# A change to a kernel

A Trainium2 kernel in raw Bass. Each change is traced through the code before it is run; then its result is given, and at the end why.

## The inputs

The reference program's inputs, by name, type and shape:

~~~text
L0_attn_x: float32 [2, 1024, 256]
L0_attn_norm_w: float32 [256]
L0_attn_norm_b: float32 [256]
L0_attn_x_proj_w: float32 [256, 256]
L0_attn_dt_proj_w: float32 [256, 128]
L0_attn_dt_proj_b: float32 [256]
L0_attn_A_log: float32 [256, 64]
L0_attn_D_param: float32 [256]
L0_attn_out_proj_w: float32 [256, 256]
L0_ffn_gate_w: float32 [64, 256]
L0_ffn_gate_bias: float32 [64]
L0_ffn_w_up_shared: float32 [256, 512]
L0_ffn_w_down_shared: float32 [512, 256]
L0_ffn_w1_experts: float32 [64, 256, 128]
L0_ffn_w2_experts: float32 [64, 128, 256]
~~~

## The kernel

This version passes the check below. Parts that the changes do not touch are left out, as marked.

~~~python
import numpy as np
import concourse.bass as bass
from concourse import mybir
from contextlib import ExitStack
P = 128
T = 2048
NBATCH = 2
L = T // NBATCH
D = 256
N = 64
RANK = 128
PERIOD = 64
EXPERTS, TOPK, GROUPS, TOPG = 64, 6, 8, 4
INTER, SHARED = 128, 512
SCALE = 2.5
EPS = 1e-5
BIG = 1e30
TT = T // P
BLK = 8
CH = D // BLK
PAIRS = CH // 2
SL = NBATCH * PAIRS
GRP = 8
PRE = 1
NPRE = PRE * SL
LATE = (BLK - 1) * SL + 7
COMB = 9
MBUF = 3
NPAIR = 80
SLOTS = SL // 2 * (BLK - 1 - PRE)
REST = 8
FIRST = 2
DEFER = 0
NMT = 2 * NPAIR
NXT = NMT
DLEAD, GLEAD, ULEAD = 2, 4, 3
SUB = 4
NPK = 4
NGS = 4
GSLEAD = 8
YPART = {1: (0, 6), 3: (6, 11), 5: (11, 16)}
assert LATE == (BLK - 1) * SL + GSLEAD - 1 and NMT >= (T * TOPK + EXPERTS * (P - 1)) // P
PARTS = 3
ROWS = PARTS * 2 * SUB
RING = 12
def state_space_and_experts(nc, x, xprojT, dtT, vecs, A_l, outT, gateT, gbias, w_up, w_down, w_exp, out):
    f32, bf16 = mybir.dt.float32, mybir.dt.bfloat16
    i32, u32 = mybir.dt.int32, mybir.dt.uint32
    ALU, ACT, AX = mybir.AluOpType, mybir.ActivationFunctionType, mybir.AxisListType
    ctx = ExitStack()
    with ctx:
        def sb(name, shape, dt=f32):
            return ctx.enter_context(nc.sbuf_tensor(name, shape, dt))
        def sem(name):
            return ctx.enter_context(nc.semaphore(name))
        pk_d = nc.dram_tensor("pk_d", (NBATCH * D // (2 * SUB), P, 512), bf16, kind="Internal").ap()
        xg_d = nc.dram_tensor("xg_d", (NXT * P, D), f32, kind="Internal").ap()
        xs_d = nc.dram_tensor("xs_d", (T, D), f32, kind="Internal").ap()
        yg_d = nc.dram_tensor("yg_d", (NMT * P, D), f32, kind="Internal").ap()
        g_d = nc.dram_tensor("g_d", (D, NBATCH, L), f32, kind="Internal").ap()
        ys_d = nc.dram_tensor("ys_d", (D, NBATCH, L), f32, kind="Internal").ap()
        map_d = nc.dram_tensor("map_d", (2 * P, 1), u32, kind="Internal").ap()
        X = sb("X", [P, TT, D])
        XN = sb("XN", [P, TT, D])
        xnT = sb("xnT", [P, 2, T])
        vec = sb("vec", [P, 2, 4])
        wn = sb("wn", [P, TT, TOPK])
        slot = sb("slot", [P, TOPK, TT], i32)
        emap = sb("emap", [1, 2 * P], u32)
        ident = sb("ident", [P, P])
# ... lines 71 to 73 left out
        CB = sb("CB", [P, NBATCH, PERIOD, 32])
        H = sb("H", [P, 2 * GRP, L])
        U = sb("U", [P, 4, L])
        GS = sb("GS", [P, 2, L])
        PK = sb("PK", [P, NPK, 512], bf16)
        sel = sb("sel", [P, SUB, P], bf16)
        YS = sb("YS", [P, 2, P])
        XG = sb("XG", [P, MBUF, 2, D])
        WE = sb("WE", [P, MBUF, 2, 2 * INTER + D])
        W1 = WE[:, :, :, 0:2 * INTER].rearrange("p a u (k i) -> p a u k i", k=2)
        W2 = WE[:, :, :, 2 * INTER:]
        XT = sb("XT", [P, 2, 2, P])
        RL = sb("RL", [P, 2, P])
        AS = sb("AS", [P, 2, P])
        YO = sb("YO", [P, MBUF, 2, D])
        ps = ctx.enter_context(nc.psum_tensor("ps", [P, 8, 512], f32))
# ... lines 90 to 101 left out
        prt = [flat(H[:, 9:10, :]), YO[:, 0:2, :, :].rearrange("p m u d -> p (m u d)").bitcast(bf16)
               .rearrange("p (a t) -> p a t", t=L)]
        gslot = [X[:, 4 * n:4 * n + 4, :].rearrange("p a d -> p (a d)") for n in range(NGS)]
        wup = WE[:, 0, :, :]
        wdn = WE[:, 1, :, :].rearrange("p u (k m) -> p (u k) m", k=2)
        hid = [WE[:, 2, 0, :], WE[:, 2, 1, :], XG[:, 0, :, :].rearrange("p u d -> p (u d)"),
               XG[:, 1, :, :].rearrange("p u d -> p (u d)")]
        shared_out = [RL[:, :, :].rearrange("p u t -> p (u t)"), AS[:, :, :].rearrange("p u t -> p (u t)"),
                      XG[:, 2, 0, :], XG[:, 2, 1, :]]
        wo = sb("wo", [P, 2, D])
        dwo = sb("dwo", [P, 2, D])
        yT = X[:, :, :].rearrange("p a d -> p (a d)").rearrange("p (h b t) -> p h b t", h=2, b=NBATCH)
        sc = U[:, 2, :]
        scb = U[:, 0, :]
        ra = U[:, 1, :]
        rb = H[:, 7, :]
        OH = [H[:, 8 + k // 2, k % 2 * 512:(k % 2 + 1) * 512].bitcast(bf16) for k in range(TOPK)]
        pos = H[:, 11, :]
        tot = H[:, 12, :]
# ... lines 121 to 142 left out
        x_again = sem("x_again")
# ... lines 144 to 149 left out
        consts = sem("consts")
# ... lines 151 to 186 left out
        slots_ready = sem("slots_ready")
# ... lines 188 to 205 left out
        moe_out = sem("moe_out")
        dwo_ready = sem("dwo_ready")
        y_turned = sem("y_turned")
        up_mm = sem("up_mm")
        up_relu = sem("up_relu")
        up_sq = sem("up_sq")
        fin_mm = sem("fin_mm")
        fin_free = sem("fin_free")
        comb = sem("comb")
        out_ready = sem("out_ready")
        s_acur = [sem(f"decay_rates_loaded{b}") for b in range(2)]
        s_pk = [sem(f"parts_loaded{n}") for n in range(NPK)]
        s_gs = [sem(f"g_rows_loaded{n}") for n in range(NGS)]
        g_stored = sem("g_stored")
        g_copied = sem("g_copied")
        ga_bcast = sem("ga_bcast")
        s_we = [sem(f"experts_loaded{b}") for b in range(MBUF)]
        sel_ready = sem("sel_ready")
        s_ys = [sem(f"y_stored{b}") for b in range(2)]
        s_mx = [sem(f"moe_loaded{b}") for b in range(MBUF)]
        s_mo = [sem(f"moe_stored{b}") for b in range(MBUF)]
        s_y = [sem(f"y_{k}_loaded") for k in ("first_half", "second_half", "last_block", "last_groups")]
        s_g = [sem(f"rows_gathered{b}") for b in range(RING)]
        s_os = [sem(f"out_stored{b}") for b in range(2)]
        def row(n):
            return WE[:, n % RING // 4, n % 4 // 2, n % 2 * D:(n % 2 + 1) * D]
        def at_least_0(value):
            return max(value, 0) if isinstance(value, int) else value
        def vector_tile(i):
            return i < NPRE or i >= LATE or i % 4 == 3
        def on_gpsimd(it, c):
            return not vector_tile(it * SL + c) if isinstance(it, int) else c % 4 != 3
        def by_gpsimd(it, c):
            if isinstance(it, int):
                return sum(not vector_tile(i) for i in range(it * SL + c))
            return (it - PRE) * (SL // 4 * 3) + c // 4 * 3 + min(c % 4, 3)
        def by_vector(it, c):
            if isinstance(it, int):
                return sum(vector_tile(i) for i in range(it * SL + c))
            return NPRE + (it - PRE) * (SL // 4) + c // 4
        def by_dma(it, c):
            if isinstance(it, int):
                return sum(not vector_tile(i) and i % 2 == 0 for i in range(it * SL + c))
            return (it - PRE) * (SL // 2) + (c + 1) // 2
        def by_act(it, c):
            if isinstance(it, int):
                return sum(not vector_tile(i) and i % 4 == 1 for i in range(it * SL + c))
            return (it - PRE) * (SL // 4) + (c + 2) // 4
        def dma_slot(c):
            return c // 2 % NGS
        def act_slot(c):
            return c // 4 % 2
        def g_rows_dma(it, c):
            return on_gpsimd(it, c) and c % 2 == 0
        def g_copy_act(it, c):
            return on_gpsimd(it, c) and c % 4 == 1
        def two_g(it, c):
            return isinstance(it, int) and (it * SL + c < NPRE or it * SL + c >= LATE)
        def half_g(it, c):
            return not two_g(it, c) and not on_gpsimd(it, c)
        def a_tile(c):
            return ps[:, 2 * (c % 2):2 * (c % 2) + 2, :].rearrange("p a c -> p (a c)")
        def copy_step(i, k):
            return {(NPRE + 1, 0): 28, (NPRE + 1, 1): 29, (NPRE + 5, 0): 30}.get((i, k), i - 8 + 2 * k)
        def copies(it, s):
            n = it * SL + s if isinstance(it, int) else 3 * SL + s
            return [(k, i - n + s) for i in range(n, n + 10) for k in range(2)
                    if NPRE <= i < LATE and i % 4 == 1 and copy_step(i, k) == n]
        def beyond(it, c):
            return isinstance(it, int) and it * SL + c >= BLK * SL
        PAIR_SLOT = [n for n in range(FIRST, SLOTS - 2) if (n - FIRST) % REST != REST - 1][:NPAIR]
        assert len(PAIR_SLOT) == NPAIR
        def pair_in(n):
            return PAIR_SLOT.index(n) if n in PAIR_SLOT else None
        def pairs_until(n):
            return sum(a <= n for a in PAIR_SLOT)
        block = ctx.enter_context(nc.Block())
        JOBS = ([(kind, 2 * g + h, who) for g in range(4) for kind, who in (("xn2T", "dve"), ("xnT", "act")) for h in range(2)]
                + [("dpre", q, "act") for q in range(3)] + [("dt", q, "dve") for q in range(2)]
                + [("dpre", 3, "act")] + [("dt", q, "dve") for q in range(2, 4)]
                + [("logit", q, "act") for q in range(2)] + [("B", q, "act") for q in range(4)]
                + [("C", q, "dve") for q in range(2)]
                + [("prefix", q, "act") for q in range(4)] + [("dt", q, "dve") for q in range(4, 8)])
        JN = {(k, q): n for n, (k, q, _) in enumerate(JOBS)}
        def bank_user(n):
            return n - 8 if n < 36 else n - 4
        def job_bank(n):
            return n % 8 if n < 36 else n - 36
        assert JN["prefix", 0] == 32 and JN["dt", 4] == 36 and [job_bank(JN["B", q]) for q in (2, 3)] == [4, 5]
        SH_FIRST, SH_LAST = 12, 26
        def shared_bank(step):
            return 4 + step % 2 if step < SH_LAST else 6
        def evac_no(n):
            return sum(1 for _, _, c in JOBS[:n + 1] if c == JOBS[n][2])
        @block.sync
        def _(sp):
# ... lines 302 to 316 left out
            def store_zeros(first, last):
                for c in range(first, last):
                    sp.dma_start(zr[:, 8 * c:8 * c + 8, :], zeros).then_inc(zeros_stored, 16)
# ... lines 320 to 325 left out
            def load_rates(block_no, b):
                sp.dma_start(Acur[:, b, :], Aneg[:, bass.ds(block_no * PAIRS, PAIRS)]).then_inc(s_acur[b], 16)
            def load_sub(block_no, q):
                sub = q // (PAIRS // SUB) * (D // (2 * SUB)) + q % (PAIRS // SUB)
                sp.dma_start(PK[:, q % NPK, :],
                             pk_d[bass.ds(block_no * (PAIRS // SUB) + sub, 1)].rearrange("s (c r) t -> (s r) c t", r=16))\
                    .then_inc(s_pk[q % NPK], 16)
            def load_g(block_no, c):
                b, pair = c // PAIRS % NBATCH, c % PAIRS
                for d2 in (1, 0):
                    sp.dma_start(gslot[dma_slot(c)][d2 * N:(d2 + 1) * N, :],
                                 g_d[bass.ds(block_no * CH + 2 * pair + d2, 1), b, :].broadcast_to((N, L)))\
                        .then_inc(s_gs[dma_slot(c)], 16)
            def store_parts(q, kind, split):
                h, b = q // 2, q % 2
                sp.wait_ge(split, q + 1)
                for a in range(PARTS):
                    src = prt[q % 2][:, kind, :] if a == 2 else prt3[q % 2][:, 2 * kind + a, :]
                    dst = pk_d.rearrange("s (c k f a) t -> (s c) k f a t", k=2, f=2, a=4)
                    c0 = b * D + h * P
                    sp.dma_start(dst[c0:c0 + P, kind, :, a], src.rearrange("p (f t) -> p f t", f=2))\
                        .then_inc(parts_stored, 16)
                if kind == 1:
                    sp.dma_start(g_d[h * P:(h + 1) * P, b, :], l_t[q % 2]).then_inc(g_stored, 16)
# ... lines 350 to 373 left out
            def load_inputs(p):
                sp.dma_start(XG[:, p % MBUF, :, :],
                             xg_d[p * 2 * P:(p + 1) * 2 * P, :].rearrange("(u p) d -> p u d", p=P))\
                    .then_inc(s_mx[p % MBUF], 16)
            def experts_of(p):
                return [sp.value_load(emap[0:1, bass.ds(p * 2 + u, 1)], min_val=0, max_val=EXPERTS - 1)
                        for u in range(2)]
            def load_weights(es, p):
                for u in range(2):
                    sp.dma_start(WE[:, p % MBUF, u, :],
                                 w_exp[bass.ds(es[u], 1)].rearrange("e p n -> (e p) n")).then_inc(s_we[p % MBUF], 16)
            def store_group(F, blk, s):
                par = s // GRP % 2
                sp.wait_ge(y_evac, F + 1)
                b, half = (s // PAIRS), (s // GRP) % 2
                for d2 in range(2):
                    dst = ys_d.rearrange("(k w g q) b (r c) -> k w b q r g c", k=BLK, w=2, q=2, r=PERIOD)
                    dst = dst[bass.ds(blk, 1), half, b, d2].rearrange("k r g c -> (k r) g c")
                    src = YS[d2:P - 1 + d2:2, par, :].rearrange("r (g c) -> r g c", g=GRP)
                    sp.dma_start(dst, src).then_inc(s_ys[par], 16)
            def body(it, moe):
                for s in range(SL):
                    if it == 0 and s == 20:
                        sp.wait_ge(sh_ready, TT)
                        sp.dma_start(xs_d.rearrange("(k p) d -> p k d", p=P), X[:, :, :]).then_inc(xs_stored, 16)
                    if it == PRE and s == 2 * FIRST - 4:
                        sp.wait_ge(scattered, 16 * TT * TOPK)
                        for p in range(MBUF):
                            load_inputs(p)
                            load_weights(experts_of(p), p)
                    if s % PAIRS == 0:
                        if not beyond(it, s + PAIRS):
                            sp.wait_ge(scan_done, it * SL + s)
                            load_rates(it + s // PAIRS, 1 - s // PAIRS)
                    if s % SUB == 0:
                        q = s // SUB + NPK - 1
                        if not beyond(it, q * SUB):
                            sp.wait_ge(dt_bcast, it * SL + (q - NPK + 1) * SUB + 1)
                            load_sub(it + q // (SL // SUB), q % (SL // SUB))
                    c = s + GSLEAD
                    if not beyond(it, c) and g_rows_dma(it, c):
                        n = by_gpsimd(it, c - 2 * NGS)
                        sp.wait_ge(xs_stored, 16)
                        if not isinstance(n, int) or it * SL + c - 2 * NGS >= NPRE:
                            sp.wait_ge(u_pool, n + 3)
                        load_g(it + c // SL, c % SL)
                    if s % GRP == GRP - 1:
                        F = it * 4 + s // GRP - 1
                        if not (isinstance(F, int) and F < 0):
                            ps_, pblk = ((s - GRP), it) if s >= GRP else (s - GRP + SL, it - 1)
                            store_group(F, pblk, ps_)
                    if it == BLK - 1 and s == 2 * GRP - 1:
                        sp.wait_ge(u_pool, by_gpsimd(BLK, 0) + 2)
                        for par in range(2):
                            sp.wait_ge(s_ys[par], 32 * ((BLK - 1) * 2))
                        sp.dma_start(yT[:, 0, :, :], ys_d[0:P, :, :]).then_inc(s_y[0], 16)
                        sp.dma_start(yT[0:P - CH, 1, :, :], ys_d[P:D - CH, :, :]).then_inc(s_y[1], 16)
                    if it == BLK - 1 and s == 26:
                        for par in range(2):
                            sp.wait_ge(s_ys[par], 32 * (BLK * 2 - 1))
                        sp.dma_start(yT[P - CH:, 1, 0, :], ys_d[D - CH:D, 0, :]).then_inc(s_y[2], 16)
                    if moe and s % 2 == 1:
                        n = (it - PRE) * (SL // 2) + s // 2
                        done, taken = pair_in(n - 2), pair_in(n)
                        if done is not None and done + MBUF < NPAIR:
                            es = experts_of(done + MBUF)
                            sp.wait_ge(moe_L2, done + 2)
                            load_weights(es, done + MBUF)
                        if taken is not None and taken + MBUF < NPAIR:
                            sp.wait_ge(moe_T, taken + 1)
                            load_inputs(taken + MBUF)
                        if done is not None:
                            sp.wait_ge(moe_out, done + 3)
                            sp.dma_start(yg_d[done * 2 * P:(done + 1) * 2 * P, :].rearrange("(u p) d -> p u d", p=P),
                                         YO[:, done % MBUF, :, :]).then_inc(s_mo[done % MBUF], 16)
# ... lines 449 to 469 left out
        def _(pool):
            nc.gpsimd.memset(CB[:, :, :, :], 0.0).then_inc(zero_set, 1)
            nc.gpsimd.memset(ident[:, :], 0.0).then_inc(pchain, 1)
            nc.gpsimd.memset(sel[:, :, :], 0.0).then_inc(pchain, 1)
            pool.wait_ge(pchain, 1)
            nc.gpsimd.affine_select(out=ident[:, :], in_=ident[:, :], compare_op=ALU.not_equal, fill=1.0,
                                    base=0, pattern=[[-1, P]], channel_multiplier=1).then_inc(consts, 1)
            nc.gpsimd.memset(tri, 1.0).then_inc(pchain, 1)
            nc.gpsimd.memset(ltri, 1.0).then_inc(pchain, 1)
            nc.gpsimd.memset(onesb, 1.0).then_inc(consts, 1)
            nc.gpsimd.memset(YS[:, 0, 0:1], 0.0).then_inc(u_pool, 2)
            nc.gpsimd.memset(YS[:, 0, 1:2], 0.0).then_inc(moe_L2, 1)
            nc.gpsimd.memset(YS[:, 0, 2:3], 0.0).then_inc(moe_out, 2)
            for par in range(MBUF):
                nc.gpsimd.memset(YS[:, 0, 3 + par:4 + par], 0.0).then_inc(s_mo[par], 16)
            nc.gpsimd.iota(iota_e, pattern=[[1, EXPERTS]], base=0, channel_multiplier=0,
                           allow_small_or_imprecise_dtypes=True).then_inc(consts, 1)
            nc.gpsimd.iota(pid, pattern=[[P, 2]], base=0, channel_multiplier=1,
                           allow_small_or_imprecise_dtypes=True).then_inc(consts, 1)
            pool.wait_ge(pchain, 4)
            tv = tri.rearrange("p (g h) -> p g h", g=GROUPS)
            nc.gpsimd.affine_select(out=tv, in_=tv, compare_op=ALU.is_gt, fill=0.0, base=0,
                                    pattern=[[1, GROUPS], [-1, GROUPS]], channel_multiplier=0)\
                .then_inc(consts, 1)
            nc.gpsimd.affine_select(out=ltri, in_=ltri, compare_op=ALU.is_gt, fill=0.0, base=0,
                                    pattern=[[1, P]], channel_multiplier=-1).then_inc(consts, 1)
            pool.wait_ge(consts, 6)
            for a in range(PARTS):
                for g in range(4):
                    pool.wait_ge(sel_ready, 4 * a + g)
                    v = sel[32 * g:32 * g + 32, :, :].rearrange("p j (h n) -> p j h n", h=2)
                    nc.gpsimd.affine_select(out=v, in_=v, compare_op=ALU.not_equal, fill=1.0, base=-2 * SUB * a,
                                            pattern=[[-2, SUB], [-1, 2], [0, N]], channel_multiplier=1)\
                        .then_inc(sel_ready, 1)
            pool.wait_ge(sel_ready, 4 * PARTS)
            def scatter(n):
                k, t = n // TT, n % TT
                pool.indirect_dma_start(xg_d, bass.IndirectOffsetOnAxis(ap=slot[:, k, t:t + 1].bitcast(u32), axis=0),
                                        XN[:, t, :], None).then_inc(scattered, 16)
            def body(it):
                for s in range(SL):
                    c = s + GLEAD
                    if not beyond(it, c) and on_gpsimd(it, c):
                        rows = gslot[dma_slot(c)] if g_rows_dma(it, c) else GS[:, act_slot(c), :]
                        if g_rows_dma(it, c):
                            pool.wait_ge(s_gs[dma_slot(c)], (by_dma(it, c) - dma_slot(c)) * 32 // NGS + 32)
                        else:
                            pool.wait_ge(g_copied, 2 * by_act(it, c) + 2)
                        pool.wait_ge(scan_done, it * SL + c - 3)
                        b = c // PAIRS % NBATCH
                        nc.gpsimd.tensor_tensor(U[:, c % 4, :], rows, B2[:, b * L:(b + 1) * L],
                                                ALU.mult).then_inc(u_pool, 1)
                    i = it * SL + c - NPRE
                    if 0 <= i < 4 * (DEFER // 3) and i % 4 != 2:
                        scatter(TT * TOPK - DEFER + i // 4 * 3 + min(i % 4, 2))
            def g_split(q, stage):
                h, b = q // 2, q % 2
                if stage == 0:
                    pool.wait_ge(dt_done, q + 1)
                    nc.gpsimd.tensor_tensor(l_t[b], z_t[b], xn2T[:, h, b * L:(b + 1) * L], ALU.mult).then_inc(g_done, 1)
                elif stage == 1:
                    pool.wait_ge(first_g, q + 1)
                    nc.gpsimd.tensor_tensor(u_t[b], l_t[b], prt3[b][:, 2, :], ALU.subtract).then_inc(rest_g, 1)
                else:
                    pool.wait_ge(second_g, q + 1)
                    nc.gpsimd.tensor_tensor(prt[b][:, 1, :], u_t[b], prt3[b][:, 3, :], ALU.subtract).then_inc(split_g, 1)
            def weight(k):
                pool.wait_ge(oh_ready, k + 1)
                if k >= 2:
                    pool.wait_ge(wn_summed, k - 1)
                nc.gpsimd.tensor_tensor(weighted[k % 2], OH[k], sc, ALU.mult).then_inc(oh_sc, 1)
            def position(k):
                pool.wait_ge(pos_ready, 1)
                pool.wait_ge(wn_summed, TOPK)
                nc.gpsimd.tensor_tensor(weighted[k // 2], OH[k], pos, ALU.mult).then_inc(oh_pos, 1)
            def add_shared(first, last):
                for t in range(first, last):
                    pool.wait_ge(sh_copied, t + 1)
                    nc.gpsimd.tensor_tensor(X[:, t, :], shared_out[t % 4], X[:, t, :], ALU.add).then_inc(sh_ready, 1)
            for stage in range(3):
# ... lines 550 to 556 left out
            add_shared(4, 8)
            pool.wait_ge(slots_ready, 1)
            pool.wait_ge(zeros_stored, 16 * (NXT // 8 + 4))
            for n in range(8):
                scatter(n)
# ... lines 562 to 567 left out
                scatter(n)
            add_shared(12, TT)
            for n in range(44, TT * TOPK - DEFER):
                scatter(n)
            for it in range(PRE):
                body(it)
            for it in range(PRE, BLK - 1):
                body(it)
            body(BLK - 1)
            for par in range(MBUF):
                pool.wait_ge(s_mo[par], 16 + 16 * len(range(par, NPAIR, MBUF)))
            for t in range(TT):
                for k in range(TOPK):
                    n = t * TOPK + k
                    pool.wait_ge(comb, at_least_0(n - RING + 1))
                    pool.indirect_dma_start(row(n), None, yg_d,
                                            bass.IndirectOffsetOnAxis(ap=slot[:, k, t:t + 1].bitcast(u32), axis=0))\
                        .then_inc(s_g[n % RING], 16)
        @block.scalar
        def _(act):
            act.wait_ge(stats_ready, 1)
            nc.scalar.activation(rstd[:, :, :], rtmp[:, :, :], ACT.Sqrt).then_inc(sqrt_ready, 1)
            for t in range(TT):
                act.wait_ge(xn_ready, t + 1)
                nc.scalar.activation(XN2[:, t, :], XN[:, t, :], ACT.Copy, scale=rstd[:, 1, t:t + 1]).then_inc(xn2_ready, 1)
            for q in range(8):
                act.wait_ge(job_done, JN["xnT", q] + 1)
# ... lines 595 to 597 left out
            for q in range(4):
                n = JN["dpre", q]
                act.wait_ge(job_done, n + 1)
                nc.scalar.copy(dpre[:, 512 * q:512 * q + 512], ps[:, job_bank(n), :]).then_inc(act_evac, 1)
            def log_of_one_plus(q):
                act.wait_ge(exp_ready, q + 1)
                if q >= 2:
                    act.wait_ge(g_stored, 16 * 2)
                nc.scalar.activation(l_t[q % 2], e_t[q % 2], ACT.Ln, bias=1.0).then_inc(ln_ready, 1)
            def exp_of(q):
                act.wait_ge(z_ready, q + 1)
                nc.scalar.activation(e_t[q % 2], e_t[q % 2], ACT.Exp).then_inc(exp_ready, 1)
            def first_part(q, kind):
                act.wait_ge(g_done if kind else dt_done, q + 1)
                if q >= 2:
                    act.wait_ge(parts_stored, 16 * 12)
                nc.scalar.copy(prt3[q % 2][:, 2 * kind, :], l_t[q % 2] if kind else z_t[q % 2])\
                    .then_inc(first_g if kind else first_t, 1)
            def second_part(q, kind):
                act.wait_ge(rest_g if kind else rest_t, q + 1)
                nc.scalar.copy(prt3[q % 2][:, 2 * kind + 1, :], u_t[q % 2] if kind else e_t[q % 2])\
                    .then_inc(second_g if kind else second_t, 1)
# ... lines 620 to 643 left out
            for h in range(2):
                nc.scalar.activation(dwo[:, h, :], wo[:, h, :], ACT.Copy, scale=vec[:, h, 3:4]).then_inc(dwo_ready, 1)
            def shared_steps(first, last):
                for s in range(first, last):
# ... lines 648 to 655 left out
                    else:
                        t = 4 * q + i - 4
                        act.wait_ge(sh_mm, t + 1)
                        act.wait_ge(sh_ready, at_least_0(t - 3))
                        nc.scalar.copy(shared_out[t % 4], bank[:, 0:D]).then_inc(sh_copied, 1)
            shared_steps(0, SH_FIRST)
            for q in range(4):
                n = JN["prefix", q]
                act.wait_ge(job_done, n + 1)
                dst = pos if q < 2 else tot
                nc.scalar.copy(dst[:, 512 * (q % 2):512 * (q % 2) + 512], ps[:, job_bank(n), :]).then_inc(act_evac, 1)
            shared_steps(SH_FIRST, 20)
            exp_of(2)
# ... lines 669 to 685 left out
            def decay(it, c):
                b, pair = c // PAIRS % NBATCH, c % PAIRS
                if pair == 0:
                    act.wait_ge(s_acur[b], (it + c // SL + 1) * 16)
                act.wait_ge(dt_bcast, it * SL + c + 1)
                nc.scalar.activation(a_tile(c), a_tile(c), ACT.Exp, scale=Acur[:, b, pair:pair + 1]).then_inc(a_ready, 1)
            def turn(h, b, first, last):
                yv = yT[:, h, b, :].rearrange("p (r c) -> p c r", r=PERIOD)[:, first:last, :]
                zv = xnT[:, h, b * L:(b + 1) * L].rearrange("p (c r) -> p c r", r=PERIOD)[:, first:last, :]
                nc.scalar.copy(zv, yv).then_inc(y_turned, 1)
            def evac_group(F, par):
                if isinstance(F, int) and F < 0:
                    return
                act.wait_ge(y_filled, F + 1)
                act.wait_ge(s_ys[par], at_least_0((F - par) * 16))
                nc.scalar.copy(YS[:, par, :], ps[:, 7, 0:P]).then_inc(y_evac, 1)
            def body(it, moe):
                for s in range(SL):
                    if not beyond(it, s + DLEAD):
                        decay(it, s + DLEAD)
                    if it == 0 and s % 2 == 1 and SH_LAST + s // 2 < 2 * TT:
                        shared_steps(SH_LAST + s // 2, SH_LAST + s // 2 + 1)
                    i = s // 2
                    n = (it - PRE) * (SL // 2) + i
                    done, middle, taken = ((pair_in(n - k) if moe and s % 2 == 0 else None) for k in (2, 1, 0))
                    if done is not None:
                        outputs(done)
                    if middle is not None:
                        m = middle + 1
                        act.wait_ge(moe_L1, m)
                        nc.scalar.activation(RL[:, :, :], ps[:, 4, 0:2 * P].rearrange("p (u t) -> p u t", u=2), ACT.Relu)\
                            .then_inc(moe_relu, 1)
                        act.wait_ge(moe_relu, m)
                        act.wait_ge(moe_L2, m)
                        nc.scalar.activation(AS[:, :, :], RL[:, :, :], ACT.Square).then_inc(moe_sq, 1)
                    if taken is not None:
                        act.wait_ge(moe_T, taken + 1)
                        nc.scalar.copy(XT[:, :, :, :].rearrange("p u k t -> p (u k t)"), ps[:, 6, :]).then_inc(moe_xT, 1)
                    for k, c in copies(it, s):
                        act.wait_ge(ga_bcast, 2 * by_act(it, c) + k + 1)
                        if k == 0 and not (isinstance(it, int) and it * SL + c - 8 < NPRE):
                            act.wait_ge(u_pool, by_gpsimd(it, c - 8) + 3)
                        nc.scalar.copy(GS[:, act_slot(c), 512 * k:512 * k + 512], ps[:, 5, :]).then_inc(g_copied, 1)
                    if it == BLK - 1 and s in (20, 21):
                        if s == 20:
                            act.wait_ge(s_y[0], 16)
                        turn(0, s - 20, 0, PERIOD // 4)
                    if it == BLK - 1 and s == SL - 1:
                        act.wait_ge(s_y[1], 16)
                        act.wait_ge(s_y[2], 16)
                        turn(1, 0, 0, PERIOD // 4)
                    if s % GRP == 5:
                        evac_group(it * 4 + s // GRP - 1, (s // GRP - 1) % 2)
            def outputs(p):
                act.wait_ge(moe_L2, p + 2)
                act.wait_ge(s_mo[p % MBUF], p // MBUF * 16 + 16)
                nc.scalar.copy(YO[:, p % MBUF, :, :].rearrange("p u d -> p (u d)"), ps[:, 6, :]).then_inc(moe_out, 1)
            for c in range(DLEAD):
                decay(0, c)
            for it in range(PRE):
                body(it, False)
            for it in range(PRE, BLK - 1):
                body(it, True)
            body(BLK - 1, False)
            evac_group(BLK * 4 - 1, 1)
            act.wait_ge(s_y[3], 32)
            for c in (0, 8):
                turn(1, 1, c, c + 8)
        @block.vector
        def _(dve):
            count = [0]
            def link(ins):
                count[0] += 1
                ins.then_inc(chain, 1)
                dve.wait_ge(chain, count[0])
            V = nc.vector
# ... lines 762 to 772 left out
            link(V.tensor_tensor(nwt[:, 0, :], nwt[:, 0, :], mv[:, :, 1], ALU.mult))
            V.tensor_scalar(rtmp[:, 1, :], nwt[:, 0, :], EPS, None, ALU.add).then_inc(stats_ready, 1)
            dve.wait_ge(sqrt_ready, 1)
            link(V.reciprocal(rstd[:, :, :], rstd[:, :, :]))
# ... lines 777 to 916 left out
            def summed(k, src):
                return V.tensor_reduce(rc[:, 256 + 16 * k:272 + 16 * k], t64(src), AX.X, ALU.add)
# ... lines 919 to 925 left out
            V.tensor_copy(slot[:, :, :], rc[:, 256:256 + 96].rearrange("p (k t) -> p k t", k=TOPK))\
                .then_inc(slots_ready, 1)
            dve.wait_ge(zeros_stored, 16 * (NXT // 8 + 4))
            for b in range(2):
# ... lines 930 to 934 left out
                V.tensor_copy(cv[N:P, :, 1:512:34], cp[N:P, :, :]).then_inc(dve_evac, 1)
            dve.wait_ge(slots_ready, 1)
            steps_of_two(1)
            dve.wait_ge(split_t, 4)
            dve.wait_ge(g_done, 4)
            def product(it, c, k):
                b = c // PAIRS % NBATCH
                if two_g(it, c):
                    dve.wait_ge(g_bcast, 2 * by_vector(it, c) + 2)
                    V.tensor_tensor(U[:, c % 4, :].rearrange("p (a c) -> p a c", a=2), ps[:, 4:6, :],
                                    B2[:, b * L:(b + 1) * L].rearrange("p (a c) -> p a c", a=2), ALU.mult)\
                        .then_inc(g_used, 2)
                else:
                    dve.wait_ge(g_bcast, 2 * by_vector(it, c) + k + 1)
                    V.tensor_tensor(U[:, c % 4, 512 * k:512 * k + 512], ps[:, 4, :],
                                    B2[:, b * L + 512 * k:b * L + 512 * k + 512], ALU.mult).then_inc(g_used, 1)
            def scan(it, s):
# ... lines 952 to 955 left out
                if s % GRP == 0:
                    dve.wait_ge(y_filled, at_least_0(it * 4 + s // GRP - 1))
                if on_gpsimd(it, s):
                    dve.wait_ge(u_pool, by_gpsimd(it, s) + 3)
# ... lines 960 to 962 left out
                V.tensor_tensor_scan(H[:, (s // GRP % 2) * GRP + s % GRP, :],
                                     a_tile(s), U[:, s % 4, :], 0.0, ALU.mult, ALU.add).then_inc(scan_done, 1)
            def body(it, moe):
                for s in range(SL):
                    scan(it, s)
                    if not beyond(it, s + 1) and half_g(it, s + 1):
                        product(it, s + 1, 1)
                    if not beyond(it, s + ULEAD) and not on_gpsimd(it, s + ULEAD):
                        product(it, s + ULEAD, 0)
                    if isinstance(it, int) and it == BLK - 1 and s >= COMB:
                        for n in range(TT * TOPK * (s - COMB) // (SL - COMB), TT * TOPK * (s - COMB + 1) // (SL - COMB)):
                            combine(n)
            def combine(n):
                t, k = n // TOPK, n % TOPK
                dve.wait_ge(s_g[n % RING], 16 * (n // RING + 1))
                if n:
                    dve.wait_ge(comb, n)
                else:
                    dve.wait_ge(x_again, 16)
                V.scalar_tensor_tensor(XN[:, t, :], row(n), wn[:, t, k:k + 1], XN[:, t, :], ALU.mult, ALU.add)\
                    .then_inc(comb, 1)
            for c in range(ULEAD):
                product(0, c, 0)
            for it in range(PRE):
                body(it, False)
            for it in range(PRE, BLK - 1):
                body(it, True)
            body(BLK - 1, False)
            dve.wait_ge(comb, TT * TOPK)
            for t in range(TT):
                dve.wait_ge(fin_mm, t + 1)
                V.tensor_tensor(XN[:, t, :], ps[:, t % 7, 0:D], XN[:, t, :], ALU.add)\
                    .then_inc(out_ready, 1)
        @block.tensor
        def _(pe):
            mm = nc.tensor.matmul
            def shared_step(s):
                q, i = s // 8, s % 8
                o = ps[:, shared_bank(s), :]
                if s > SH_LAST:
                    if i <= 4:
                        pe.wait_ge(up_sq, 4 * q + i)
                    else:
                        pe.wait_ge(sh_copied, 4 * q + i - 4)
                elif i < 2:
                    pe.wait_ge(sh_copied, at_least_0(4 * q - 2 + i + 1))
                elif i < 6:
                    pe.wait_ge(up_sq, 4 * q + i - 1)
                else:
                    pe.wait_ge(sh_copied, 4 * q + i - 5)
                if i < 4:
                    for k in range(2):
                        ins = nc.tensor.matmul(o, wup[:, k, i * P:(i + 1) * P], xnT[:, k, 512 * q:512 * q + 512],
                                               start=(k == 0), stop=(k == 1))
                    ins.then_inc(up_mm, 1)
                else:
                    pe.wait_ge(up_sq, 4 * q + 4)
                    for k in range(4):
                        nc.tensor.matmul(o[:, 0:D], hid[k][:, (i - 4) * P:(i - 3) * P], wdn[:, k, :],
                                         start=(k == 0), stop=False)
                    t = 4 * q + i - 4
                    pe.wait_ge(dwo_ready, 2)
                    for h in range(2):
                        ins = nc.tensor.matmul(o[:, 0:D], xnT[:, h, t * P:(t + 1) * P], dwo[:, h, :],
                                               start=False, stop=(h == 1))
                    ins.then_inc(sh_mm, 1)
            for n, (kind, q, _) in enumerate(JOBS):
# ... lines 1030 to 1040 left out
                if kind in ("xnT", "xn2T"):
                    if n == 0:
                        pe.wait_ge(consts, 1)
                    src = XN if kind == "xnT" else XN2
                    h, g4 = q % 2, q // 2
# ... lines 1046 to 1085 left out
            def y_rows(F, s, first, last):
                b = s // PAIRS
                hb = H[:, (s // GRP % 2) * GRP:(s // GRP % 2) * GRP + GRP, :]\
                    .rearrange("p g (c r) -> p g c r", r=PERIOD)
                if first == 0:
                    pe.wait_ge(scan_done, (F + 1) * GRP)
                    pe.wait_ge(y_evac, F)
                for i in range(first, last):
                    for j in range(4):
                        o = ps[32 * j:32 * j + 32, 7, 0:P].rearrange("p (g c) -> p g c", g=GRP)
                        ins = mm(o, CB[:, b, 16 * j + i, :], hb[:, :, :, 16 * j + i], start=(i == 0), stop=(i == 15))
                if last == 16:
                    ins.then_inc(y_filled, 1)
            def parts_for(it, c):
                q = c // SUB
                pe.wait_ge(s_pk[q % NPK], (it * (SL // SUB // NPK) + q // NPK + 1) * 16)
            def spread(g, c, bank):
                return mm(ps[:, bank, :], sel[32 * g:32 * g + ROWS, c % SUB, :],
                          PK[32 * g:32 * g + ROWS, c // SUB % NPK, :], start=True, stop=True)
            def bcast_dt(it, c):
                parts_for(it, c)
                pe.wait_ge(scan_done, at_least_0(it * SL + c - 1))
                spread(0, c, 2 * (c % 2))
                spread(1, c, 2 * (c % 2) + 1).then_inc(dt_bcast, 1)
            def bcast_g(it, c, k):
                v = by_vector(it, c)
                parts_for(it, c)
                if two_g(it, c):
                    pe.wait_ge(g_used, 2 * v)
                    if it * SL + c >= LATE:
                        pe.wait_ge(moe_relu, NPAIR)
                        pe.wait_ge(g_copied, 2 * by_act(BLK, 0))
                    spread(2, c, 4)
                    spread(3, c, 5).then_inc(g_bcast, 2)
                else:
                    pe.wait_ge(g_used, 2 * v + k)
                    spread(2 + k, c, 4).then_inc(g_bcast, 1)
            def bcast_ga(it, c, k):
                a = by_act(it, c)
                parts_for(it, c)
                if isinstance(it, int) and it * SL + c == NPRE + 1:
                    pe.wait_ge(g_used, 2 * NPRE)
                if k or not isinstance(a, int) or a:
                    pe.wait_ge(g_copied, 2 * a + k)
                spread(2 + k, c, 5).then_inc(ga_bcast, 1)
            def body(it, moe):
                for s in range(SL):
                    i = s // 2
                    n = (it - PRE) * (SL // 2) + i
                    done, middle, taken = ((pair_in(n - k) if moe and s % 2 == 0 else None) for k in (2, 1, 0))
                    if not beyond(it, s + DLEAD):
                        bcast_dt(it, s + DLEAD)
                    for k, c in ((1, s + 2), (0, s + GLEAD)):
                        if not beyond(it, c) and half_g(it, c):
                            if moe and pairs_until(n - 1):
                                pe.wait_ge(moe_relu, pairs_until(n - 1))
                            elif isinstance(it, int) and it == BLK - 1:
                                pe.wait_ge(moe_relu, NPAIR)
                            bcast_g(it, c, k)
                    if s % 2 == 1:
                        for k, c in copies(it, s):
                            bcast_ga(it, c, k)
                    if done is not None:
                        second_layer(done, pairs_until(n - 1))
                    if middle is not None:
                        c = s + 3 - s % 4
                        pe.wait_ge(g_used, 2 * by_vector(it, c) + 1 + s % 4 // 2)
                        pe.wait_ge(moe_xT, middle + 1)
                        pe.wait_ge(s_we[middle % MBUF], middle // MBUF * 32 + 32)
                        for u in range(2):
                            for k in range(2):
                                ins = mm(ps[:, 4, u * P:(u + 1) * P], W1[:, middle % MBUF, u, k, :], XT[:, u, k, :],
                                         start=(k == 0), stop=(k == 1))
                        ins.then_inc(moe_L1, 1)
                    if taken is not None:
                        pe.wait_ge(s_mx[taken % MBUF], taken // MBUF * 16 + 16)
                        pe.wait_ge(moe_out, pairs_until(n - 2) + 2)
                        for k in range(4):
                            ins = nc.tensor.transpose(ps[:, 6, k * P:(k + 1) * P],
                                                      XG[:, taken % MBUF, k // 2, k % 2 * P:(k % 2 + 1) * P], ident[:, :])
                        ins.then_inc(moe_T, 1)
                    F = it * 4 + s // GRP - 1
                    if not (isinstance(F, int) and F < 0) and s % GRP in YPART:
                        y_rows(F, (s // GRP * GRP - GRP) % SL, *YPART[s % GRP])
                    if not beyond(it, s + GLEAD) and two_g(it, s + GLEAD):
                        bcast_g(it, s + GLEAD, 0)
                    if it == 0 and s % 2 == 0 and SH_LAST + s // 2 < 2 * TT:
                        shared_step(SH_LAST + s // 2)
                    if s % 2 == 0:
                        for k, c in copies(it, s):
                            bcast_ga(it, c, k)
            def second_layer(p, copied):
                pe.wait_ge(moe_sq, p + 1)
                pe.wait_ge(moe_xT, copied)
                for u in range(2):
                    ins = mm(ps[:, 6, u * D:(u + 1) * D], AS[:, u, :], W2[:, p % MBUF, u, :], start=True, stop=True)
                ins.then_inc(moe_L2, 1)
            pe.wait_ge(sel_ready, 12)
            bcast_g(0, 0, 0)
            for c in range(DLEAD):
                bcast_dt(0, c)
            for c in range(1, GLEAD):
                bcast_g(0, c, 0)
            for it in range(PRE):
                body(it, False)
            for it in range(PRE, BLK - 1):
                body(it, True)
            body(BLK - 1, False)
            def project(t, h):
                return mm(ps[:, t % 7, 0:D], xnT[:, h, t * P:(t + 1) * P], wo[:, h, :], start=(h == 0), stop=(h == 1))
            y_rows(BLK * 4 - 1, SL - GRP, 0, 16)
            pe.wait_ge(g_used, 2 * by_vector(BLK, 0))
            pe.wait_ge(g_copied, 2 * by_act(BLK, 0))
            pe.wait_ge(moe_out, NPAIR + 2)
            pe.wait_ge(y_turned, 3)
            for t in range(TT // 2):
                pe.wait_ge(out_ready, at_least_0(t - 6))
                project(t, 0)
                project(t, 1).then_inc(fin_mm, 1)
            for t in range(TT // 2, TT - 1):
                pe.wait_ge(out_ready, t - 6)
                project(t, 0)
            for t in range(TT // 2, TT - 1):
                pe.wait_ge(y_turned, 4 + t // 12)
                project(t, 1).then_inc(fin_mm, 1)
            pe.wait_ge(out_ready, TT - 7)
            project(TT - 1, 0)
            project(TT - 1, 1).then_inc(fin_mm, 1)
def kernel(**inputs):
# ... lines 1215 to 1219 left out
    def rows(m):
        return m.reshape(2, P, -1).transpose(1, 0, 2)
# ... lines 1222 to 1237 left out
    args = [nc.dram_tensor(k, v.shape, mybir.dt.from_np(v.dtype), kind="ExternalInput").ap() for k, v in arrays.items()]
    args.append(nc.dram_tensor("out_dram", (T, D), mybir.dt.float32, kind="ExternalOutput").ap())
# ... lines 1240 to 1243 left out
~~~

## The check

Each version is built for the chip and then run in the instruction-level simulator with its race detector on. The run must end, and the outputs must be finite and agree with the reference within bounds. A version can fail by a data race, a semaphore race, a deadlock, NaN or inf, wrong values, a read of memory that it has not written, or a refusal by the build. The simulator fills memory that was never written with NaN and refuses most reads of bytes that still belong to an earlier tile.

## Change 1, to the kernel above

~~~diff
--- before.py
+++ after.py
@@ -24,11 +24,13 @@
 PRE = 1
 NPRE = PRE * SL
 LATE = (BLK - 1) * SL + 7
-COMB = 9
+COMB = 2
+ON_PE = 4
+EARLY = 12
 MBUF = 3
 NPAIR = 80
 SLOTS = SL // 2 * (BLK - 1 - PRE)
-REST = 8
+REST = 14
 FIRST = 2
 DEFER = 0
 NMT = 2 * NPAIR
@@ -108,6 +110,7 @@
                XG[:, 1, :, :].rearrange("p u d -> p (u d)")]
         shared_out = [RL[:, :, :].rearrange("p u t -> p (u t)"), AS[:, :, :].rearrange("p u t -> p (u t)"),
                       XG[:, 2, 0, :], XG[:, 2, 1, :]]
+        scaled = [XT[:, u, k, :] for u in range(2) for k in range(2)] + [RL[:, 0, :], RL[:, 1, :], AS[:, 0, :], AS[:, 1, :]]
         wo = sb("wo", [P, 2, D])
         dwo = sb("dwo", [P, 2, D])
         yT = X[:, :, :].rearrange("p a d -> p (a d)").rearrange("p (h b t) -> p h b t", h=2, b=NBATCH)
@@ -212,6 +215,8 @@
         fin_mm = sem("fin_mm")
         fin_free = sem("fin_free")
         comb = sem("comb")
+        scaled_ident = sem("scaled_ident")
+        rows_summed = sem("rows_summed")
         out_ready = sem("out_ready")
         s_acur = [sem(f"decay_rates_loaded{b}") for b in range(2)]
         s_pk = [sem(f"parts_loaded{n}") for n in range(NPK)]
@@ -279,6 +284,13 @@
             return PAIR_SLOT.index(n) if n in PAIR_SLOT else None
         def pairs_until(n):
             return sum(a <= n for a in PAIR_SLOT)
+        def share(n, s):
+            a, b = (min(max(n * (k - COMB) // (SL - COMB), 0), n) for k in (s, s + 1))
+            return range(a, b)
+        def sums(t):
+            return ps[:, 6, 0:D]
+        def added(t, k):
+            return 3 * t + k - ON_PE + 1
         block = ctx.enter_context(nc.Block())
         JOBS = ([(kind, 2 * g + h, who) for g in range(4) for kind, who in (("xn2T", "dve"), ("xnT", "act")) for h in range(2)]
                 + [("dpre", q, "act") for q in range(3)] + [("dt", q, "dve") for q in range(2)]
@@ -522,6 +534,21 @@
                     i = it * SL + c - NPRE
                     if 0 <= i < 4 * (DEFER // 3) and i % 4 != 2:
                         scatter(TT * TOPK - DEFER + i // 4 * 3 + min(i % 4, 2))
+                    n = it * SL + c - (LATE - EARLY)
+                    if n == 0:
+                        for par in range(MBUF):
+                            pool.wait_ge(s_mo[par], 16 + 16 * len(range(par, NPAIR, MBUF)))
+                    if 0 <= n < EARLY:
+                        gather(n)
+            def gather(n):
+                t, k = n // TOPK, n % TOPK
+                if t >= 2 and k < ON_PE:
+                    pool.wait_ge(rows_summed, t - 1)
+                elif t >= 2:
+                    pool.wait_ge(comb, added(t - 2, k))
+                pool.indirect_dma_start(row(n), None, yg_d,
+                                        bass.IndirectOffsetOnAxis(ap=slot[:, k, t:t + 1].bitcast(u32), axis=0))\
+                    .then_inc(s_g[n % RING], 16)
             def g_split(q, stage):
                 h, b = q // 2, q % 2
                 if stage == 0:
@@ -574,15 +601,8 @@
             for it in range(PRE, BLK - 1):
                 body(it)
             body(BLK - 1)
-            for par in range(MBUF):
-                pool.wait_ge(s_mo[par], 16 + 16 * len(range(par, NPAIR, MBUF)))
-            for t in range(TT):
-                for k in range(TOPK):
-                    n = t * TOPK + k
-                    pool.wait_ge(comb, at_least_0(n - RING + 1))
-                    pool.indirect_dma_start(row(n), None, yg_d,
-                                            bass.IndirectOffsetOnAxis(ap=slot[:, k, t:t + 1].bitcast(u32), axis=0))\
-                        .then_inc(s_g[n % RING], 16)
+            for n in range(EARLY, TT * TOPK):
+                gather(n)
         @block.scalar
         def _(act):
             act.wait_ge(stats_ready, 1)
@@ -693,6 +713,15 @@
                 yv = yT[:, h, b, :].rearrange("p (r c) -> p c r", r=PERIOD)[:, first:last, :]
                 zv = xnT[:, h, b * L:(b + 1) * L].rearrange("p (c r) -> p c r", r=PERIOD)[:, first:last, :]
                 nc.scalar.copy(zv, yv).then_inc(y_turned, 1)
+            def scale_ident(m):
+                t, k = m // ON_PE, m % ON_PE
+                if m == 0:
+                    act.wait_ge(consts, 1)
+                    act.wait_ge(slots_ready, 1)
+                if t >= 2:
+                    act.wait_ge(rows_summed, t - 1)
+                nc.scalar.activation(scaled[m % len(scaled)], ident[:, :], ACT.Copy, scale=wn[:, t, k:k + 1])\
+                    .then_inc(scaled_ident, 1)
             def evac_group(F, par):
                 if isinstance(F, int) and F < 0:
                     return
@@ -734,6 +763,9 @@
                         act.wait_ge(s_y[1], 16)
                         act.wait_ge(s_y[2], 16)
                         turn(1, 0, 0, PERIOD // 4)
+                    if it == BLK - 1:
+                        for m in share(TT * ON_PE, s + 1):
+                            scale_ident(m)
                     if s % GRP == 5:
                         evac_group(it * 4 + s // GRP - 1, (s // GRP - 1) % 2)
             def outputs(p):
@@ -969,18 +1001,25 @@
                         product(it, s + 1, 1)
                     if not beyond(it, s + ULEAD) and not on_gpsimd(it, s + ULEAD):
                         product(it, s + ULEAD, 0)
-                    if isinstance(it, int) and it == BLK - 1 and s >= COMB:
-                        for n in range(TT * TOPK * (s - COMB) // (SL - COMB), TT * TOPK * (s - COMB + 1) // (SL - COMB)):
-                            combine(n)
-            def combine(n):
-                t, k = n // TOPK, n % TOPK
+                    if it == BLK - 1:
+                        for t in share(TT, s):
+                            if t:
+                                add_sum(t - 1)
+                            for k in range(ON_PE, TOPK):
+                                combine(t, k)
+            def combine(t, k):
+                n = t * TOPK + k
                 dve.wait_ge(s_g[n % RING], 16 * (n // RING + 1))
-                if n:
-                    dve.wait_ge(comb, n)
+                if t == 0 and k == ON_PE:
+                    dve.wait_ge(x_again, 16)
                 else:
-                    dve.wait_ge(x_again, 16)
+                    dve.wait_ge(comb, added(t, k) - 1)
                 V.scalar_tensor_tensor(XN[:, t, :], row(n), wn[:, t, k:k + 1], XN[:, t, :], ALU.mult, ALU.add)\
                     .then_inc(comb, 1)
+            def add_sum(t):
+                dve.wait_ge(rows_summed, t + 1)
+                dve.wait_ge(comb, 3 * t + 2)
+                V.tensor_tensor(XN[:, t, :], sums(t), XN[:, t, :], ALU.add).then_inc(comb, 1)
             for c in range(ULEAD):
                 product(0, c, 0)
             for it in range(PRE):
@@ -988,7 +1027,8 @@
             for it in range(PRE, BLK - 1):
                 body(it, True)
             body(BLK - 1, False)
-            dve.wait_ge(comb, TT * TOPK)
+            add_sum(TT - 1)
+            dve.wait_ge(comb, 3 * TT)
             for t in range(TT):
                 dve.wait_ge(fin_mm, t + 1)
                 V.tensor_tensor(XN[:, t, :], ps[:, t % 7, 0:D], XN[:, t, :], ALU.add)\
@@ -1171,9 +1211,23 @@
                         bcast_g(it, s + GLEAD, 0)
                     if it == 0 and s % 2 == 0 and SH_LAST + s // 2 < 2 * TT:
                         shared_step(SH_LAST + s // 2)
+                    if it == BLK - 1:
+                        for m in share(TT * ON_PE, s):
+                            add_row(m // ON_PE, m % ON_PE)
                     if s % 2 == 0:
                         for k, c in copies(it, s):
                             bcast_ga(it, c, k)
+            def add_row(t, k):
+                n = t * TOPK + k
+                if n == 0:
+                    pe.wait_ge(moe_out, NPAIR + 2)
+                if t and k == 0:
+                    pe.wait_ge(comb, 3 * t)
+                pe.wait_ge(scaled_ident, t * ON_PE + k + 1)
+                pe.wait_ge(s_g[n % RING], 16 * (n // RING + 1))
+                ins = mm(sums(t), scaled[(t * ON_PE + k) % len(scaled)], row(n), start=(k == 0), stop=(k == ON_PE - 1))
+                if k == ON_PE - 1:
+                    ins.then_inc(rows_summed, 1)
             def second_layer(p, copied):
                 pe.wait_ge(moe_sq, p + 1)
                 pe.wait_ge(moe_xT, copied)
@@ -1200,6 +1254,8 @@
             pe.wait_ge(y_turned, 3)
             for t in range(TT // 2):
                 pe.wait_ge(out_ready, at_least_0(t - 6))
+                if t == 6:
+                    pe.wait_ge(comb, 3 * TT)
                 project(t, 0)
                 project(t, 1).then_inc(fin_mm, 1)
             for t in range(TT // 2, TT - 1):
~~~

### Trace

1. The diff, hunk by hunk.
- Constants: `COMB` 9 to 2, new `ON_PE = 4` and `EARLY = 12`, `REST` 8 to 14. These move the MoE pair slots and the final combine.
- `scaled`: eight [P,128] views over `XT`, `RL` and `AS`.
- Two semaphores: `scaled_ident` and `rows_summed`.
- Helpers `share`, `sums` (PSUM bank 6, columns 0 to 255) and `added`.
- GpSimd: `gather(n)` into `row(n)` (in `WE`). Twelve are issued inside the body, the rest after it. The old loop goes.
- ScalarE: `scale_ident` in the last block, one step ahead.
- VectorE: `combine(t, k)` for k = 4 and 5 only, plus `add_sum(t)`, and a new tail wait.
- TensorE: `add_row(t, k)` in the last block, and a `comb` wait before `project(6)`.

2. `REST = 14`. With SLOTS = 96, n-2 runs from 0 to 91, and 13, 27, 41, 55, 69 and 83 are dropped, leaving 86, cut to 80. The last kept n-2 is 85, so the last slot is 87; its `done` step is n = 89, which is it = 6, s = 18 (19 on SP). The assert holds, and the pairs end inside the `moe` blocks.

3. Early gathers. On GpSimd n = it*32 + s + 4 - 219, so n = 0 falls at it = 6, s = 23 and n = 11 at it = 7, s = 2. Do they overwrite weights still in use? At n = 0 the wait on every `s_mo[par]` covers all 80 stores. A store waits on `moe_out`, which follows `moe_L2`, which follows both layers' matmuls on the TensorE queue. The last store is issued by SP at it = 6, s = 19 and needs no product of `U` that comes after this wait. The removed `s_mo` waits are therefore kept in a new place. Closed by `pool.wait_ge(s_mo[par], ...)`.

4. Ring reuse. Row n reuses row n-12, that is (t-2, k). For k < 4 `rows_summed >= t-1` means the sum of t-2 is finished. For k of 4 or 5 `comb >= added(t-2, k)`. The order on VectorE is combine(0,4) = 1, combine(0,5) = 2, add_sum(0) = 3, combine(1,4) = 4, and so on; `added(1,4) = 4`, which agrees. The final `comb` is 48 = 3*TT.

5. `scaled` slots. Slot m % 8 is reused two t later, and `rows_summed >= t-1` guards that. Is the first write safe against the MoE readers? ScalarE ran `outputs(79)` after `moe_L2 >= 81`, so both layers of pair 79 have read `XT` and `AS`. ScalarE's own Square of `RL` precedes the second layer through `moe_sq`. The scale operand `wn` is a [P,1] column, guarded by `slots_ready`; its writer lies in omitted lines. Operands are fp32 SBUF, with fp32 PSUM output for TensorE's matmul, legal for both engines.

6. Bank 6. `add_row` at n = 0 waits `moe_out >= 82`, so the last MoE read of bank 6 is over. Each later group starts after `comb >= 3*t`, the completion of `add_sum(t-1)`. The first matmul has `start=True`. The Trainium skill's PSUM page calls for a guard by bank and quadrant, and these waits provide it. `project(6)` waits `comb >= 48`. Only the progress of these waits remains to be tested.

7. Can TensorE's `pe.wait_ge(comb, 3 * t)` stall work that VectorE needs before it reaches `add_sum(t-1)`? The two engines divide the steps with the same function but different totals: `share(64, s)` on TensorE and `share(16, s)` on VectorE.
 - First trip: TensorE s = 2 takes m = 0, 1. ScalarE makes them at s = 1 through `share(64, 2)`. VectorE takes t = 0 at s = 3, `16*2//30 = 1`.
 - t = 1: m = 4 falls in TensorE s = 4 (`64*2//30 = 4`, `64*3//30 = 6`). VectorE's t = 1 is at s = 5 (`16*3//30 = 1`, `16*4//30 = 2`). At step 5 VectorE first runs `product(7, 8, 0)`, whose `bcast_g(7, 8, 0)` is issued at TensorE step 4, ahead of `add_row`. `scan(7, 5)` has its broadcast from step 3. So this one proceeds.
 - A lag of one step is thus harmless: at step s TensorE has issued `bcast_dt` up to c = s+2 and the two-bank `bcast_g` up to c = s+4 (`GLEAD`), while VectorE at step s' needs c = s'+3 (`ULEAD`).

8. Does the lag ever reach two? t = 4 is the middle trip.
 - TensorE s = 9: `64*7//30 = 14` and `64*8//30 = 17`, so m = 14, 15, 16. m = 16 is `add_row(4, 0)`, which waits `comb >= 12`.
 - `comb` 12 is `add_sum(3)`, as 3*3 + 3 = 12. It runs when VectorE handles t = 4.
 - VectorE: step 9 gives `16*7//30 = 3` to `16*8//30 = 4`, so t = 3 (`add_sum(2)`, then combine(3,4) and combine(3,5), `comb` 11). Step 10 gives 4 to `16*9//30 = 4`, nothing. Step 11 gives 4 to `16*10//30 = 5`, so t = 4.
 - At step 11, `product(it, s + ULEAD, 0)` = `product(7, 14, 0)` stands before the `share` loop. Index 224 + 14 = 238 is at least `LATE` = 231, so `on_gpsimd` is false and `two_g` is true. It waits `g_bcast >= 2*by_vector(7, 14) + 2`.
 - That increment comes from `bcast_g(7, 14, 0)`, issued by TensorE when s + GLEAD = 14, at s = 10. TensorE is held at step 9 by m = 16.

9. Does anything break the circle? The `half_g` path excludes c = 14, because `half_g` needs `not two_g`. `g_bcast` rises only in `bcast_g`, in TensorE program order. `comb` rises only in `combine` and `add_sum` on VectorE, which stops at its own earlier wait in step 11. No other engine raises either semaphore. `comb` stays at 11 and TensorE never reaches step 10. The circle does not depend on timing.

10. Remaining places. At t = 2 and 3 the lag is one step (TensorE s = 6 and 8, VectorE s = 7 and 9), so nothing earlier sticks. t = 5 and 6 would again lag by two. ScalarE's `rows_summed >= t-1` looks back two t and is met. The tail `add_sum(15)` and `project` waits have correct counts.

11. Weighing: buffers, bank 6 and the ring are well ordered, and no race appears before block 7, step 9. The fault met first, on every schedule, is the mutual wait between TensorE's `comb >= 12` at step 9 and VectorE's `g_bcast` wait for c = 14 at step 11. The forecast is that the run stops in a deadlock.

Verdict before the run: it deadlocks (chance of passing: 3 in 100).

### Result

The version deadlocked.

~~~text
DeadlockException: Deadlock detected!
simulate(): machine quiescent with 17 timeline(s) still parked — deadlock:
  core 0 I-13988: parked on SemWait { wait: SyncWait { sync_type: semaphore, id: 180, ant_name: Some("comb"), wait_mode: sem_ge_imm, wait_value: Some(12), wait_reg: None }, receive_overhead_ns: 12 }
  core 0 I-3408: parked on SemWait { wait: SyncWait { sync_type: semaphore, id: 158, ant_name: Some("dt_bcast"), wait_mode: sem_ge_imm, wait_value: Some(237), wait_reg: None }, receive_overhead_ns: 0 }
  core 0 I-4509: parked on SemWait { wait: SyncWait { sync_type: semaphore, id: 182, ant_name: Some("rows_summed"), wait_mode: sem_ge_imm, wait_value: Some(5), wait_reg: None }, receive_overhead_ns: 8 }
  core 0 I-6650: parked on SemWait { wait: SyncWait { sync_type: semaphore, id: 158, ant_name: Some("dt_bcast"), wait_mode: sem_ge_imm, wait_value: Some(237), wait_reg: None }, receive_overhead_ns: 8 }
[cut]
~~~

## Trying a fix

Step 8 found it. The parked `comb` wait for 12 is `add_row(4, 0)` in TensorE step 9, before `bcast_dt` can raise `dt_bcast` to 237. A repair must put TensorE's wait no earlier than VectorE's step for t; grouping by `share(TT, s)` also covers later trips.

~~~diff
--- before.py
+++ after.py
@@ -1213,6 +1213,7 @@
                         shared_step(SH_LAST + s // 2)
                     if it == BLK - 1:
-                        for m in share(TT * ON_PE, s):
-                            add_row(m // ON_PE, m % ON_PE)
+                        for t in share(TT, s):
+                            for k in range(ON_PE):
+                                add_row(t, k)
                     if s % 2 == 0:
                         for k, c in copies(it, s):
~~~

TensorE now meets t = 4 in step 11, after `bcast_g(7, 14, 0)` in step 10, so VectorE reaches `add_sum(3)`. Each `add_sum(t - 1)` needs only an earlier TensorE group. ScalarE's `share(TT * ON_PE, s + 1)` still finishes the fourth scaled identity one step before its group, and the totals stay 64, 16 and 48. The remaining risk is a race or wrong values in the later trips and tail that the deadlock hid. Chance of passing: 87 in 100.

The patched version passed the check.

The pass confirms that cycle is cured, and bears out the later trips and the tail in the simulator; the patched version was not run on a chip. The try's "must put TensorE's wait no earlier than VectorE's step for t" is too strong: step 7 shows a lag of one step to be harmless. The patch keeps the split of the rows, but gives up issuing a group's first rows in earlier TensorE steps.

## Why change 1 failed

The rule is code order: a queue stopped at a wait issues nothing later, so a wait may count only work that needs nothing from behind it. The Trainium skill's page on debugging hangs lists unsatisfiable semaphore waits among the causes, so a chip would hang too (not run). Before the change TensorE had no `comb` wait in block 7; in the printed code, the waits on `comb` were GpSimd's ahead of its gathers and VectorE's on its own earlier work.

The trace in hindsight. Steps 8 and 9 decided it, and both hold: the parked `comb` wait confirms the first half, while the `g_bcast` wait is not in the printed part of the message. Recounted: last pair slot 87, first early gather at s = 23 of block 6, t = 2 and 3 with a lag of one step, t = 5 and 6 with two. Step 10 did not list t = 12 to 14, which also lag by two. Step 5 left the writer of `wn` to omitted lines. The deadlock said nothing of races later than the stop. The patched version passed with the buffers, gathers and waits of steps 3 to 6 unchanged, which supports those steps for the simulator.

To carry over. When two in-order queues share out work by a floor formula with different totals, tabulate for each item the step on both sides and compare the lag with the lead of the broadcasts. Include middle trips: here the first four items fit and the fifth did not.
